# A change to a kernel

A Trainium2 kernel in raw Bass. Each change is traced through the code before it is run; then its result is given, and at the end why.

## The inputs

The reference program's inputs, by name, type and shape:

~~~text
x: float32 [4, 1024, 256]
ctx_1024: float32 [4, 77, 256]
_lenS2: int32 [4]
L0_attn_ln_w: float32 [256]
L0_attn_ln_b: float32 [256]
L0_attn_Wq: float32 [256, 256]
L0_attn_Wk: float32 [256, 256]
L0_attn_Wv: float32 [256, 512]
L0_attn_conv_q: float32 [256, 4]
L0_attn_conv_k: float32 [256, 4]
L0_attn_conv_v: float32 [512, 4]
L0_attn_Wb: float32 [256, 4]
L0_attn_Wa: float32 [256, 4]
L0_attn_A_log: float32 [4]
L0_attn_dt_bias: float32 [4]
L0_attn_Wg: float32 [256, 512]
L0_attn_norm_w: float32 [128]
L0_attn_Wo: float32 [512, 256]
L0_xattn_Wq: float32 [256, 1024]
L0_xattn_Wk: float32 [256, 1024]
L0_xattn_Wv: float32 [256, 1024]
L0_xattn_Wo: float32 [1024, 256]
L0_xattn_q_norm_w: float32 [64]
L0_xattn_k_norm_w: float32 [64]
L0_ffn_router_w: float32 [8, 256]
L0_ffn_gate_w: float32 [8, 256, 512]
L0_ffn_gate_b: float32 [8, 512]
L0_ffn_up_w: float32 [8, 256, 512]
L0_ffn_up_b: float32 [8, 512]
L0_ffn_down_w: float32 [8, 512, 256]
L0_ffn_down_b: float32 [8, 256]
~~~

## The kernel

This version passes the check below. Parts that the changes do not touch are left out, as marked.

~~~python
from contextlib import ExitStack, contextmanager
import numpy as np
import concourse.bass as bass
from concourse import mybir
P = 128
F32 = mybir.dt.float32
I32 = mybir.dt.int32
ALU = mybir.AluOpType
ACT = mybir.ActivationFunctionType
AX_X = mybir.AxisListType.X
BATCH, SEQ, D = 4, 1024, 256
KD = D // P
TILES = BATCH * SEQ // P
BLK = 4
BT = BLK * P
BLOCKS = TILES // BLK
H, HK, HV, TAPS = 4, 64, 128, 4
DK, DV = H * HK, H * HV
QKV = 2 * DK + DV
CHUNKS = SEQ // P
EPS = 1e-5
NORM_EPS = 1e-6
G_BETA, G_CUM, G_END, G_NEG, G_ALL = 0, H, 2 * H, 3 * H, 4 * H
GATES = 4 * H + 2
DECAY_FLOOR = -200.0
XH, XD, CTX = 16, 64, 77
XW = XH * XD
KC = CTX + CTX % 2
NE, FF = 8, 512
FK = FF // P
ENT = 4
FT = (TILES * P * 2) // P + NE - 1
REGION = TILES + 1
C_ID, C_LE, C_GT, C_GE, C_ONE = 0, P, 2 * P, 3 * P, 4 * P
HP = P // 2
# ... lines 36 to 39 left out
C_LT = C_BLK + 2
C_IOTA = C_LT + P
C_COL = C_IOTA + P
# ... lines 43 to 56 left out
        at = C_LEV + n * HP // 2
        c[:, at:at + HP // 2] = (r // (2 * s) == k[:, :HP // 2] // s) & (r % (2 * s) >= s)
    one, other = np.arange(256) // 16, np.arange(256) % 16
# ... lines 60 to 72 left out
def stage_semaphores(nc):
    taken = []
    def sem(name):
        taken.append(nc.alloc_semaphore(name=name))
        return taken[-1]
    yield sem
    nc.clear_and_free_semaphores(taken)
    nc.all_engine_barrier()
def project_stage(nc, a, s):
    with ExitStack() as ctx:
        sb = lambda n, shape: ctx.enter_context(nc.sbuf_tensor(n, shape, F32))
        bank = lambda n: ctx.enter_context(nc.psum_tensor(n, [P, 512], F32))
        sem = ctx.enter_context(stage_semaphores(nc))
# ... lines 86 to 89 left out
        con = s["con"]
# ... lines 91 to 97 left out
        eps = sb("eps1", [P, 2])
# ... lines 99 to 109 left out
        ss = sb("ss1", [P, BLK, 2 * H])
# ... lines 111 to 124 left out
        weights_in = sem("weights_in")
# ... lines 126 to 132 left out
        sd_done = sem("sd_done")
# ... lines 134 to 149 left out
        sq_done = sem("sq_done")
        ss_done = sem("ss_done")
        norm_sd = sem("norm_sd")
        norm_r = sem("norm_r")
        scaled = sem("scaled")
# ... lines 155 to 171 left out
        block = ctx.enter_context(nc.Block())
# ... lines 173 to 234 left out
        def _(pool):
            nc.gpsimd.memset(eps[:, 0:1], EPS).then_inc(consts_set, 1)
            nc.gpsimd.memset(eps[:, 1:2], NORM_EPS).then_inc(consts_set, 1)
            nc.gpsimd.memset(conv_in[0][:, :, 0:TAPS - 1], 0.0).then_inc(consts_set, 1)
            def squares(i):
                for b in range(2):
                    n = i * 2 + b
                    for k in range(2):
                        pool.wait_ge(tok_taken[0], n * (NCT // 2) + k + 1)
                        pool.wait_ge(tok_taken[1], n * (NCT // 2) + k + 1)
                        pool.wait_ge(ss_done, n)
                        part = tok[b][:, :, k * DK:(k + 1) * DK]
                        nc.gpsimd.tensor_tensor(sq[:, :, k * DK:(k + 1) * DK], part, part, ALU.mult
                                                ).then_inc(sq_done, 1)
                    if b == 0:
                        pool.wait_ge(proj_taken[0], n * (NCT // 2) + NCT // 2)
                        pool.wait_ge(proj_taken[1], n * (NCT // 2) + NCT // 2)
                        pool.wait_ge(conv_done, n * NCT)
                        ones = con[:, C_ONE:C_ONE + TAPS - 1].unsqueeze(1).broadcast_to([P, NCT, TAPS - 1])
                        nc.gpsimd.tensor_tensor(conv_in[1][:, :, 0:TAPS - 1], conv_in[0][:, :, BT:BT + TAPS - 1],
                                                ones, ALU.mult).then_inc(hist_set, 1)
                    pool.wait_ge(norm_r, n * 2 + 2)
                    v = view_heads(tok[b], 0, 2 * H, HK)
                    nc.gpsimd.tensor_tensor(v, v, rn[:].unsqueeze(3).broadcast_to([P, BLK, 2 * H, HK]),
                                            ALU.mult).then_inc(scaled, 1)
            pairs(pool, squares)
# ... lines 261 to 430 left out
        def _(dve):
# ... lines 432 to 502 left out
            def blocks(i):
                for b in range(2):
# ... lines 505 to 535 left out
                    nc.vector.reciprocal(rn[:], rn[:]).then_inc(norm_r, 1)
# ... lines 537 to 539 left out
                    logits_out(n + 1)
            pairs(dve, blocks)
            gates_end()
# ... lines 543 to 549 stand in the diff
        sp.dma_start(rows[HP * k:HP * k + HP], s["cum"].rearrange("(n t r) j -> n r t j", t=2, r=2)[tile, k].unsqueeze(0)
                     .broadcast_to([HP, 2, P])).then_inc(landed, 16)
    sp.dma_start(step[:], s["step"].rearrange("(n k) j -> n k j", k=H)[tile].unsqueeze(0).broadcast_to([P, H, P])
                 ).then_inc(landed, 16)
    sp.dma_start(keys[:], s["qkvg"][tile, :, 0:2 * DK]).then_inc(landed, 16)
def delta_stage(nc, a, s):
    with ExitStack() as ctx:
        sb = lambda n, shape: ctx.enter_context(nc.sbuf_tensor(n, shape, F32))
        sem = ctx.enter_context(stage_semaphores(nc))
        G, R, HALF = range(BATCH), range(2), range(2)
        per = lambda n, shape: [sb(f"{n}{b}", shape) for b in G]
        turn = lambda n, shape: [per(f"{n}{k}_", shape) for k in range(2)]
        con = s["con"]
# ... lines 563 to 574 stand in the diff
        Z = per("Z", [P, H, HP // 2])
        Z6 = U
        N16 = sb("N16", [P, LANE + B0])
        X16 = sb("X16", [P, LANE + B0])
        XT16 = sb("XT16", [P, LANE])
# ... lines 580 to 589 stand in the diff
        w = per("w", [P, H, P])
        u = per("u", [P, H, P])
        S = per("S", [P, 2, HV])
        ssum = per("ssum", [P, H])
        stats = per("stats2_", [P, 6])
        mv = per("mv2_", [P, 2])
        rstd = per("rstd2_", [P, 1])
# ... lines 597 to 602 stand in the diff
        B = [AB[k][:, 512:1024] for k in R]
        weights_in = sem("weights_in2")
        v_in = [sem(f"v_in{b}") for b in G]
        gx_in = [sem(f"gx_in{b}") for b in G]
        x1_out = [sem(f"x1_out{b}") for b in G]
        lane_out, n_in, img_set, u_out, t_out, u_in, t_in = [
            sem(f"d_{n}") for n in "lane_out n_in img_set u_out t_out u_in t_in".split()]
        names = ("set_up base_step base_done diag_done qkg_done ke_done late_done E_done qkT_done qkT_sb kk_half kk_done pk_done "
                 "qq_half qq_done pq_done z_done z_sb y_done y_sb x_done x_sb uf_sb "
                 "z6_done z6_sb y6_done u12_sb ks_done w_done u_done u_sb o_done s_done sq_done rs_sd rs_done "
                 "og_done ogT_done ogT_sb wo_done x_sum st_done mv_done sd_done r_done sh_done x1_done").split()
        (set_up, base_step, base_done, diag_done, qkg_done, ke_done, late_done, E_done, qkT_done, qkT_sb, kk_half, kk_done, pk_done,
         qq_half, qq_done, pq_done, z_done, z_sb, y_done, y_sb, x_done, x_sb, uf_sb,
# ... lines 616 to 621 stand in the diff
        half = lambda k: slice(HP * k, HP * k + HP)
        at = lambda c, b: c * BATCH + b + 1
        LEVS, SLOTS = (4, 5), 16
# ... lines 625 to 628 left out
        X_AT = {7: (4, G), 10: (5, FIRST), 11: (5, SECOND)}
        Z6_AT, Y6_AT = {12: FIRST, 13: SECOND}, {14: FIRST, 15: SECOND}
        flat = lambda t: t[:].rearrange("p k j -> p (k j)")
# ... lines 632 to 638 stand in the diff
                    due = [(k, n, n % 2, b) for k, n, b in sorted(due, reverse=True) if 0 <= n < CHUNKS]
                    for d in due:
                        tail(*d)
                    if 0 <= c + 1 < CHUNKS:
# ... lines 643 to 648 stand in the diff
                    if rest and 0 <= c + 2 < CHUNKS:
                        rest(f, c + 2)
        @block.sync
        def _(sp):
            sp.dma_start(w_o[:], a["L0_attn_Wo"].rearrange("(h p) n -> p h n", p=P)).then_inc(weights_in, 16)
            sp.dma_start(norm_w[:], a["L0_attn_norm_w"].rearrange("(p a) -> p a", a=1)).then_inc(weights_in, 16)
# ... lines 655 to 671 left out
            def inverses_out(c, k):
# ... lines 673 to 678 left out
                for n in range(NB):
                    part, lo = slice(n * B0, (n + 1) * B0), n % (NB // 2) * B0
# ... lines 681 to 695 left out
            def new(f, c, par):
# ... lines 697 to 713 left out
            def tail(f, c, par, b):
                if c + 1 == CHUNKS:
                    return
                if f == 1:
                    sp.wait_ge(w_done, at(c, b))
                    load_values(b, c + 1)
# ... lines 720 to 726 stand in the diff
                pool.wait_ge(qk_in[b], c * 80 + 80)
                if c:
                    pool.wait_ge(pq_done, at(c, b) - BATCH)
# ... lines 730 to 753 left out
            def new(f, c, par):
# ... lines 755 to 761 left out
            def tail(f, c, par, b):
# ... lines 763 to 766 left out
            nc.gpsimd.memset(eps[:], EPS).then_inc(set_up, 1)
            for t in (U_all, T_all):
                nc.gpsimd.memset(t[:], 0.0).then_inc(set_up, 1)
            for b in G:
                nc.gpsimd.memset(S[b][:], 0.0).then_inc(set_up, 1)
                for k in R:
# ... lines 773 to 779 stand in the diff
        def _(pe):
            def products(c, w, free, crossed, done):
                def round_of(pair, k):
                    for t in range(2):
                        for b, r in ((pair[0], k), (pair[1], 1 - k)):
                            rows = half(r)
# ... lines 786 to 794 left out
            def new(f, c, par):
# ... lines 796 to 810 left out
            def ready(f, c, par):
# ... lines 812 to 924 left out
            def tail(f, c, par, b):
# ... lines 926 to 930 left out
                    outputs(c, par, b)
                if f == 6:
                    gated_turned(c, b)
# ... lines 934 to 940 stand in the diff
                if f in (1, 2):
                    for b in (FIRST, SECOND)[f - 1]:
                        act.wait_ge(qkT_done, at(c, b))
                        if c:
                            act.wait_ge(qkg_done, at(c - 1, b))
                        nc.scalar.activation(flat(qkT[b]), M[b][:], ACT.Copy).then_inc(qkT_sb, 1)
            def ready(f, c, par):
# ... lines 948 to 962 left out
                if f in Y6_AT:
                    for b in Y6_AT[f]:
                        act.wait_ge(y6_done, at(c, b))
                        nc.scalar.activation(UF[par][b][0:HP, :, HP:P],
                                             M[b][0:HP, 0:4 * HP].rearrange("p (k j) -> p k j", k=H), ACT.Copy,
                                             scale=-1.0).then_inc(u12_sb, 1)
# ... lines 969 to 988 left out
            def normed(c, b):
                act.wait_ge(sh_done, at(c, b))
                nc.scalar.activation(x1t[b][:], x1t[b][:], ACT.Identity, bias=shift[b][:, 0:1],
                                     scale=rstd[b][:, 0:1]).then_inc(x1_done, 1)
            def tail(f, c, par, b):
# ... lines 994 to 997 left out
                if f == 6:
                    gated_out(c, b)
                if f == 8:
# ... lines 1001 to 1007 stand in the diff
                dve.wait_ge(qk_in[b], c * 80 + 80)
                dve.wait_ge(diag_done, at(c, b))
                nc.vector.tensor_tensor_scan(flat(E[b]), flat(step[b]), flat(E[b]), 0.0, ALU.mult, ALU.add
                                             ).then_inc(E_done, 1)
            steps = [0]
# ... lines 1013 to 1031 left out
            def each(v, m, left, right):
                shape = [P, m, m, m]
                for q in range(B0 // (2 * m)):
                    last = nc.vector.tensor_tensor(
                        v[:, q], left[:, q].unsqueeze(2).broadcast_to(shape),
                        right[:, q].rearrange("p j k -> p k j").unsqueeze(1).broadcast_to(shape), ALU.mult)
                return last
# ... lines 1039 to 1050 left out
            def new(f, c, par):
# ... lines 1052 to 1056 left out
            def rest(f, c):
# ... lines 1058 to 1139 left out
            def tail(f, c, par, b):
# ... lines 1141 to 1145 left out
                    residual(c, b)
                if f == 9:
                    norm_terms(c, b)
# ... lines 1149 to 1362 stand in the diff
        bank = lambda n: ctx.enter_context(nc.psum_tensor(n, [P, 512], F32))
        sem = ctx.enter_context(stage_semaphores(nc))
        T, R = range(BLK), range(2)
        XJ = XW // P
        KEYS = XH * CTX
        KCH = (KEYS + P - 1) // P
        SB_J = ((0, 3), (3, 6), (6, 8))
        TR_C = ((0, 4), (4, 8), (8, KCH))
# ... lines 1371 to 1373 left out
        con = s["con"]
        late, last = s["late"][:], s["last"][:]
        QN, XN, WN, VN = XJ * BT, KD * BT, KD * XW, KCH * D
        w_q = last[:, QN:QN + WN].rearrange("p (c n) -> p c n", c=KD)
        w_r = sb("w_r", [P, KD, NE])
        eps = sb("eps4", [P, 2])
        xq = late[:, 2 * QN + XN:2 * QN + XN + BLK * D].rearrange("p (t d) -> p t d", t=BLK)
        xr = sb("xr4", [P, BLK, D])
        kT = two("kT4_", [P, XJ, 2, KC])
        vw = [last[:, QN + WN:QN + WN + VN].rearrange("p (c d) -> p c d", d=D), sb("vw4_1", [P, KCH, D])]
        madd = two("madd4_", [P, CTX])
# ... lines 1385 to 1387 left out
        ss = sb("ss4", [P, BT])
# ... lines 1389 to 1419 left out
        S = [bank(f"xS{k}") for k in range(3)]
        TB = [bank(f"xT{k}") for k in R]
        Q, X, O = bank("xQ"), bank("xX"), bank("xO")
# ... lines 1423 to 1430 left out
        block = ctx.enter_context(nc.Block())
# ... lines 1432 to 1987 left out
def expert_stage(nc, a, s):
    with ExitStack() as ctx:
        sb = lambda n, shape, dt=F32: ctx.enter_context(nc.sbuf_tensor(n, shape, dt))
        bank = lambda n: ctx.enter_context(nc.psum_tensor(n, [P, 512], F32))
        sem = ctx.enter_context(stage_semaphores(nc))
        R, Q, W = range(4), range(2), range(8)
# ... lines 1994 to 1996 left out
        rows = [sb(f"rows6_{q}", [P, ENT]) for q in W]
# ... lines 1998 to 2016 left out
        block = ctx.enter_context(nc.Block())
# ... lines 2018 to 2021 left out
        def _(sp):
            for j in range(FT):
                q = j % 8
                if j >= 8:
                    sp.wait_ge(o_done, j - 7)
                r = sp.value_load(tile_r[0:1, j:j + 1], min_val=0, max_val=NE * REGION - 1)
                sp.dma_start(rows[q][:], lists[bass.ds(r, 1)].rearrange("n p c -> (n p) c")).then_inc(rows_in[q], 16)
# ... lines 2029 to 2188 left out
def final_stage(nc, a, s, out):
    with ExitStack() as ctx:
        sb = lambda n, shape, dt=F32: ctx.enter_context(nc.sbuf_tensor(n, shape, dt))
        sem = ctx.enter_context(stage_semaphores(nc))
        N, T = range(BLOCKS), range(BLK)
# ... lines 2194 to 2200 left out
        eps = sb("eps7", [P, 1])
        y_in = sems("y_in")
        set_up, st_done, mv_done, sd_done, r_done, sh_done, z_sum, z_done, z_out = [
            sem(f"f_{n}") for n in "set_up st_done mv_done sd_done r_done sh_done z_sum z_done z_out".split()]
        y_v = s["y"][0:2 * TILES].rearrange("(k n t) p d -> k n p t d", k=2, t=BLK)
        out_v = out.rearrange("b (c t p) d -> (b c) p t d", p=P, t=BLK)
        block = ctx.enter_context(nc.Block())
        @block.sync
        def _(sp):
            for n in N:
                if n >= 4:
                    sp.wait_ge(z_sum, n - 3)
                for k in range(2):
                    sp.dma_start(y[n % 4][:, k], y_v[k, n]).then_inc(y_in[n], 16)
            sp.wait_ge(z_out, 16 * BLOCKS)
        @block.gpsimd
        def _(pool):
            nc.gpsimd.memset(eps[:], EPS).then_inc(set_up, 1)
        @block.scalar
        def _(act):
            act.wait_ge(set_up, 1)
            def finish(n):
                act.wait_ge(sh_done, n + 1)
                for t in T:
                    last = nc.scalar.activation(z[n][:, t, :], z[n][:, t, :], ACT.Identity, bias=shift[n][:, t:t + 1],
                                                scale=rstd[n][:, t:t + 1])
                last.then_inc(z_done, 1)
                act.wait_ge(z_done, n + 1)
                act.dma_start(out_v[n], z[n][:]).then_inc(z_out, 16)
            for n in N:
                act.wait_ge(mv_done, n + 1)
                nc.scalar.activation(rstd[n][:], mv[n][:, :, 1], ACT.Sqrt, bias=eps[:, 0:1]).then_inc(sd_done, 1)
                if n:
                    finish(n - 1)
            finish(BLOCKS - 1)
        @block.vector
        def _(dve):
            def norm_terms(n):
                dve.wait_ge(sd_done, n + 1)
                nc.vector.reciprocal(rstd[n][:], rstd[n][:]).then_inc(r_done, 1)
                dve.wait_ge(r_done, n + 1)
                nc.vector.scalar_tensor_tensor(shift[n][:], mv[n][:, :, 0], -1.0, rstd[n][:], ALU.mult, ALU.mult
                                               ).then_inc(sh_done, 1)
            for n in N:
                dve.wait_ge(y_in[n], 32)
                nc.vector.tensor_tensor(z[n][:], y[n % 4][:, 0], y[n % 4][:, 1], ALU.add).then_inc(z_sum, 1)
                dve.wait_ge(z_sum, n + 1)
                for t in T:
                    nc.vector.bn_stats(stats[n][:, t, :], z[n][:, t, :]).then_inc(st_done, 1)
                dve.wait_ge(st_done, n * BLK + BLK)
                for t in T:
                    ag = nc.vector.bn_aggr(mv[n][:, t, :], stats[n][:, t, :])
                ag.then_inc(mv_done, 1)
                if n:
                    norm_terms(n - 1)
            norm_terms(BLOCKS - 1)
def build(nc, a, out):
# ... lines 2258 to 2273 left out
    with ExitStack() as kept, stage_semaphores(nc) as sem:
        sb = lambda n, shape, dt=F32: kept.enter_context(nc.sbuf_tensor(n, shape, dt))
        s["con"] = sb("con", [P, C_N])
# ... lines 2277 to 2288 stand in the diff
            s["late"] = ex("late", [P, NE * FK * D + NE * D])
            s["w_d"] = s["late"][:, 0:NE * FK * D].rearrange("p (e k d) -> p e k d", e=NE, k=FK)
            s["b_d"] = s["late"][:, NE * FK * D:NE * FK * D + NE * D].rearrange("p (e d) -> p e d", e=NE)
# ... lines 2292 to 2316 left out
~~~

## The check

Each version is built for the chip and then run in the instruction-level simulator with its race detector on. The run must end, and the outputs must be finite and agree with the reference within bounds. A version can fail by a data race, a semaphore race, a deadlock, NaN or inf, wrong values, a read of memory that it has not written, or a refusal by the build. The simulator fills memory that was never written with NaN and refuses most reads of bytes that still belong to an earlier tile.

## Change 1, to the kernel above

~~~diff
--- before.py
+++ after.py
@@ -543,7 +543,7 @@
 def first_scores(sp, s):
     tables, rows, steps, keys, landed = s["first"]
     for b in range(BATCH):
-        load_scores(sp, s, b * CHUNKS, tables[b], rows[b], steps[b], keys[b], landed[b])
+        load_scores(sp, s, b * CHUNKS, tables[b], rows[:, b], steps[:, b * H:(b + 1) * H], keys[:, b], landed[b])
 def load_scores(sp, s, tile, table, rows, step, keys, landed):
     sp.dma_start(table[:], s["gb"][tile]).then_inc(landed, 16)
     for k in range(2):
@@ -563,12 +563,13 @@
         w_o = sb("w_o", [P, H, D])
         norm_w = sb("norm_w", [P, 1])
         eps = sb("eps2", [P, 1])
-        gbt, grow, step, qk, qk_in = s["first"]
-        E = per("E", [P, H, P])
-        qkT = per("qkT", [P, 4, P])
         UNITS, B0 = BATCH * H, 16
         NB, LANE = P // B0, B0 * B0
         of_batch = lambda t: [t[:, b * H:(b + 1) * H, :] for b in G]
+        gbt, grow_all, step_all, qk_all, qk_in = s["first"]
+        grow, qk, step = [grow_all[:, b] for b in G], [qk_all[:, b] for b in G], of_batch(step_all)
+        E_all, qkT_all = sb("E", [P, UNITS, P]), sb("qkT", [P, UNITS, P])
+        E, qkT = of_batch(E_all), of_batch(qkT_all)
         PK_all = [sb(f"PK{k}_", [P, UNITS, P]) for k in range(2)]
         U_all, T_all = sb("U", [P, UNITS, HP]), sb("T", [P, UNITS, HP])
         PK, U, T = [of_batch(t) for t in PK_all], of_batch(U_all), of_batch(T_all)
@@ -580,10 +581,13 @@
         V16 = sb("V16", [P, B0 * B0 * B0 // 8])
         W16 = sb("W16", [P, HP])
         late = turn("late", [P, 2])
-        qkgT = turn("qkgT", [P, 4, P])
-        PQ = turn("PQ", [P, H, P])
-        UF = turn("UF", [P, H, P])
-        ke = turn("ke", [P, DK])
+        ROW = UNITS * P
+        even = sb("even", [P, 4 * ROW])
+        even_part = lambda k: of_batch(even[:, k * ROW:(k + 1) * ROW].rearrange("p (u j) -> p u j", j=P))
+        qkgT = [even_part(0), per("qkgT1_", [P, 4, P])]
+        PQ = [even_part(1), per("PQ1_", [P, H, P])]
+        UF = [even_part(2), per("UF1_", [P, H, P])]
+        ke = [[even[:, 3 * ROW + b * DK:3 * ROW + (b + 1) * DK] for b in G], per("ke1_", [P, DK])]
         vb = per("vb", [P, DV])
         gt = per("gt", [P, DV])
         xr = per("xr", [P, D])
@@ -597,6 +601,28 @@
         shift = per("shift2_", [P, 1])
         x1t = per("x1t", [P, D])
         og, ogT = w, u
+        XJ, PAIRS = XW // P, XW // P // 2
+        cx = grow_all[:].rearrange("p b k j -> p b (k j)")
+        w_k = qk_all[:].rearrange("p b n -> p (b n)").rearrange("p (k n) -> p k n", k=KD)
+        w_v = step_all[:].rearrange("p u j -> p (u j)").rearrange("p (k n) -> p k n", k=KD)
+        xw_o = E_all[:].rearrange("p u j -> p (u j)").rearrange("p (k n) -> p k n", k=XJ)
+        cxT = U_all[:].rearrange("p u j -> p (u j)")[:, 0:KD * BATCH * CTX].rearrange("p (k b j) -> p k b j", k=KD, b=BATCH)
+        k_sq = T_all[:].rearrange("p u j -> p (u j)")
+        k_sb = [PK_all[b // 2][:].rearrange("p u j -> p (u j)")[:, b % 2 * XW:(b % 2 + 1) * XW] for b in G]
+        v_some = qkT_all[:].rearrange("p u j -> p (u j)")
+        v_rest = sb("vT3", [P, 2 * BATCH * CTX])
+        vT = [(v_some[:, j * BATCH * CTX:(j + 1) * BATCH * CTX] if j < XJ - 2 else
+               v_rest[:, (j - XJ + 2) * BATCH * CTX:(j - XJ + 3) * BATCH * CTX]) for j in range(XJ)]
+        vw = [even[:, k * 2 * ROW:(k + 1) * 2 * ROW].rearrange("p (h d) -> p h d", d=D) for k in R]
+        kT = [t[:].rearrange("p b n -> p (b n)")[:, 0:XJ * 2 * KC].rearrange("p (j r c) -> p j r c", j=XJ, r=2)
+              for t in (qk_all, step_all)]
+        ss = per("ss3_", [P, XH])
+        nw = sb("xnw", [P, 2])
+        ctx_len = ctx.enter_context(nc.sbuf_tensor("ctx_len", [P, BATCH], I32))
+        len_f = sb("len_f", [P, BATCH])
+        valid = sb("valid", [P, BATCH])
+        madd = sb("madd3", [P, BATCH, CTX])
+        blank = sb("blank3", [P, NE * REGION, ENT])
         M = [ctx.enter_context(nc.psum_tensor(f"psM{b}", [P, 512], F32)) for b in G]
         AB = [ctx.enter_context(nc.psum_tensor(f"psAB{k}", [P, 1024], F32)) for k in R]
         A = [AB[k][:, 0:512] for k in R]
@@ -616,6 +642,13 @@
          z6_done, z6_sb, y6_done, u12_sb, ks_done, w_done, u_done, u_sb, o_done, s_done, sq_done, rs_sd, rs_done,
          og_done, ogT_done, ogT_sb, wo_done, x_sum, st_done, mv_done, sd_done, r_done, sh_done, x1_done) = [
             sem(f"d_{n}") for n in names]
+        (cx_in, cw_in, wv_in, nw_done, cxT_done, cxT_sb, k_done, vT_done, k_out, ksq_done, ss_done, ksd_done, kr_done, rm_done,
+         len_done, valid_done, m_half, madd_done, k_scaled, kT_set, kT_done, kT_sb, vT_sb, vw_done, vw_low, vw_high,
+         kT_out, vw_out, madd_out, blank_out, blank_set) = [
+            sem(f"c_{n}") for n in
+            ("cx_in cw_in wv_in nw_done cxT_done cxT_sb k_done vT_done k_out ksq_done ss_done ksd_done kr_done rm_done "
+             "len_done valid_done m_half madd_done k_scaled kT_set kT_done kT_sb vT_sb vw_done vw_low vw_high "
+             "kT_out vw_out madd_out blank_out blank_set").split()]
         block = ctx.enter_context(nc.Block())
         head = lambda slot: 2 * (slot % 2) + slot // 2
         ident = con[:, C_ID:C_ID + P]
@@ -632,7 +665,17 @@
         lanes, image = s["lanes"], s["image"]
         def left(t, lev):
             return t.rearrange("p k (m w j) -> p k m w j", w=2, j=2 ** lev)[:, :, :, 0, :]
-        def run(new, ready, tail, after=None, rest=None):
+        KEYS_AT = {1: 0, 3: 1, 5: 2, 7: 3}
+        VALUES_AT = {2: (0, 1), 4: (2, 3), 6: (4, 5), 8: (6, 7)}
+        VT_AT = {3: (0, 1), 5: (2, 3), 7: (4, 5), 9: (6, 7)}
+        SUMS_AT, ROOTS_AT, SCALED_AT = {2: 0, 4: 1, 6: 2, 8: 3}, {3: 0, 5: 1, 7: 2, 9: 3}, {4: 0, 6: 1, 8: 2, 10: 3}
+        TURNED_AT = {9: 0, 10: 1, 11: 2, 12: 3}
+        VW_AT = {9: (0,), 10: (1,), 11: (2,), 12: (3,), 13: (4, 5), 14: (6, 7), 15: (8, 9), 16: (10, 11), 17: (12, 13),
+                 18: (14, 15)}
+        VW_OUT_AT = {12: 0, 14: 1, 16: 2, 18: 3}
+        vw_banks = lambda t: (M[2], M[3]) if t < PAIRS or t % 2 else (M[0], M[1])
+        whole = at(CHUNKS - 1, BATCH - 1)
+        def run(new, ready, tail, after=None, rest=None, context=None):
             for c in range(-2, CHUNKS + 1):
                 for f in range(SLOTS):
                     due = [((f - 4 * b) % SLOTS, c - (f < 4 * b), b) for b in G]
@@ -643,6 +686,8 @@
                         ready(f, c + 1, (c + 1) % 2)
                     if 0 <= c + 2 < CHUNKS:
                         new(f, c + 2, c % 2)
+                    if context and c >= CHUNKS - 2:
+                        context((c - CHUNKS + 1) * SLOTS + f)
                     for d in due:
                         if after:
                             after(*d)
@@ -720,7 +765,43 @@
                 if f == 8:
                     sp.wait_ge(x_sum, at(c, b))
                     load_gates(b, c + 1)
-            run(new, lambda f, c, par: None, tail)
+            def context(k):
+                if k == 3 - SLOTS:
+                    for b in G:
+                        sp.wait_ge(qkg_done, at(CHUNKS - 1, b))
+                        sp.wait_ge(ke_done, at(CHUNKS - 1, b))
+                    sp.wait_ge(qkT_done, whole)
+                    sp.wait_ge(E_done, whole)
+                    sp.wait_ge(pq_done, whole)
+                    sp.dma_start(cx[0:CTX], a["ctx_1024"].rearrange("b p d -> p b d")).then_inc(cx_in, 16)
+                    sp.dma_start(w_k, a["L0_xattn_Wk"].rearrange("(k p) n -> p k n", p=P)).then_inc(cw_in, 16)
+                    sp.dma_start(ctx_len[:], a["_lenS2"].rearrange("(a b) -> a b", a=1).broadcast_to([P, BATCH])
+                                 ).then_inc(cw_in, 16)
+                    for k, n in enumerate((a["L0_xattn_q_norm_w"], a["L0_xattn_k_norm_w"])):
+                        for r in R:
+                            sp.dma_start(nw[r * XD:(r + 1) * XD, k:k + 1], n.rearrange("(p a) -> p a", a=1)
+                                         ).then_inc(cw_in, 16)
+                    sp.dma_start(w_v, a["L0_xattn_Wv"].rearrange("(k p) n -> p k n", p=P)).then_inc(wv_in, 16)
+                    sp.dma_start(xw_o, a["L0_xattn_Wo"].rearrange("(k p) n -> p k n", p=P)).then_inc(wv_in, 16)
+                if k == 2:
+                    sp.wait_ge(madd_done, 1)
+                    sp.dma_start(s["madd"].rearrange("b p c -> p b c"), madd[:]).then_inc(madd_out, 16)
+                    sp.wait_ge(blank_set, 3)
+                    sp.dma_start(s["list"].rearrange("(p n) c -> p n c", p=P), blank[:]).then_inc(blank_out, 16)
+                if k in TURNED_AT:
+                    b = TURNED_AT[k]
+                    sp.wait_ge(kT_sb, 2 * b + 2)
+                    sp.dma_start(s["kT"][b], kT[b % 2]).then_inc(kT_out, 16)
+                if k in VW_OUT_AT:
+                    b = VW_OUT_AT[k]
+                    sp.wait_ge(vw_low, PAIRS * (b + 1))
+                    sp.wait_ge(vw_high, PAIRS * (b + 1))
+                    sp.dma_start(s["vw"][b].rearrange("(h k) d -> k h d", k=CTX), vw[b % 2][0:CTX]).then_inc(vw_out, 16)
+            run(new, lambda f, c, par: None, tail, context=context)
+            sp.wait_ge(madd_out, 16)
+            sp.wait_ge(blank_out, 16)
+            sp.wait_ge(kT_out, 16 * BATCH)
+            sp.wait_ge(vw_out, 16 * BATCH)
         @block.gpsimd
         def _(pool):
             def diagonal(c, b):
@@ -773,7 +854,18 @@
                     nc.gpsimd.memset(UF[k][b][:], 0.0).then_inc(set_up, 1)
             for b in G:
                 key_ends(0, b, 0)
-            run(new, lambda f, c, par: None, tail)
+            def context(k):
+                if k == 0:
+                    nc.gpsimd.memset(blank[:], 0.0).then_inc(blank_set, 1)
+                    pool.wait_ge(blank_set, 1)
+                    nc.gpsimd.tensor_scalar(blank[:, :, 1], con[:, C_COL:C_COL + 1].broadcast_to([P, NE * REGION]),
+                                            float(2 * TILES * P), None, ALU.add).then_inc(blank_set, 1)
+                    nc.gpsimd.tensor_scalar(blank[:, :, 2], con[:, C_COL:C_COL + 1].broadcast_to([P, NE * REGION]), 0.0,
+                                            None, ALU.add).then_inc(blank_set, 1)
+                if k in (8, 9):
+                    pool.wait_ge(*((k_done, BATCH) if k == 8 else (vT_done, XJ)))
+                    nc.gpsimd.memset(kT[k - 8], 0.0).then_inc(kT_set, 1)
+            run(new, lambda f, c, par: None, tail, context=context)
             for b in G:
                 pool.wait_ge(x1_out[b], 16 * CHUNKS)
         @block.tensor
@@ -934,7 +1026,67 @@
             def after(f, c, par, b):
                 if f == 6:
                     projected(c, b)
-            run(new, ready, tail, after)
+            def keys(b):
+                pe.wait_ge(*((k_out, 2 * b) if b else (cxT_sb, 2)))
+                for h in R:
+                    for c in range(KD):
+                        mm = pe.matmul(M[h][0:CTX, :], cxT[:, c, b, :], w_k[:, c, h * 512:(h + 1) * 512],
+                                       start=c == 0, stop=c == KD - 1)
+                mm.then_inc(k_done, 1)
+            def values(j):
+                if j >= 2:
+                    pe.wait_ge(vT_sb, j - 1)
+                for c in range(KD):
+                    mm = pe.matmul(M[2 + j % 2][:, 0:BATCH * CTX], w_v[:, c, j * P:(j + 1) * P],
+                                   cxT[:, c].rearrange("p b k -> p (b k)"), start=c == 0, stop=c == KD - 1)
+                mm.then_inc(vT_done, 1)
+            def keys_turned(b):
+                pe.wait_ge(k_scaled, b + 1)
+                if b:
+                    pe.wait_ge(kT_sb, 2 * b)
+                for j in range(XJ):
+                    mm = pe.transpose(M[j // 4][:, (j % 4) * P:(j % 4) * P + CTX],
+                                      k_sb[b][0:CTX, j * P:(j + 1) * P], con[0:CTX, C_ID:C_ID + CTX])
+                mm.then_inc(kT_done, 1)
+            def values_out(t):
+                b, m = divmod(t, PAIRS)
+                if t == 0:
+                    pe.wait_ge(vT_sb, XJ)
+                elif t == PAIRS:
+                    pe.wait_ge(kT_sb, 2 * BATCH)
+                else:
+                    pe.wait_ge(vw_low, t if t < PAIRS else t - 1)
+                    pe.wait_ge(vw_high, t if t < PAIRS else t - 1)
+                for k in R:
+                    j = 2 * m + k
+                    for r in R:
+                        mm = pe.matmul(vw_banks(t)[r][0:CTX, k * D:(k + 1) * D],
+                                       vT[j][r * XD:(r + 1) * XD, b * CTX:(b + 1) * CTX], xw_o[r * XD:(r + 1) * XD, j, :],
+                                       start=True, stop=True)
+                mm.then_inc(vw_done, 1)
+            def context(k):
+                if k == 0:
+                    pe.wait_ge(cx_in, 16)
+                    pe.wait_ge(u12_sb, whole)
+                    for b in G:
+                        for c in range(KD):
+                            lo = ((b % 2) * KD + c) * P
+                            mm = pe.transpose(M[b // 2][:, lo:lo + CTX], cx[0:CTX, b, c * P:(c + 1) * P],
+                                              con[0:CTX, C_ID:C_ID + CTX])
+                        if b % 2:
+                            mm.then_inc(cxT_done, 1)
+                    pe.wait_ge(cw_in, 16 * 6)
+                if k in KEYS_AT:
+                    keys(KEYS_AT[k])
+                if k == 2:
+                    pe.wait_ge(wv_in, 32)
+                for j in VALUES_AT.get(k, ()):
+                    values(j)
+                if k in TURNED_AT:
+                    keys_turned(TURNED_AT[k])
+                for t in VW_AT.get(k, ()):
+                    values_out(t)
+            run(new, ready, tail, after, context=context)
         @block.scalar
         def _(act):
             def new(f, c, par):
@@ -1001,7 +1153,51 @@
                     deviations(c, b)
                 if f == 10:
                     normed(c, b)
-            run(new, ready, tail)
+            def context(k):
+                if k == 0:
+                    act.wait_ge(nw_done, 1)
+                    for h in R:
+                        act.wait_ge(cxT_done, h + 1)
+                        nc.scalar.activation(cxT[:, :, 2 * h:2 * h + 2].rearrange("p c b j -> p b c j"),
+                                             M[h][:].rearrange("p (b c j) -> p b c j", b=2, c=KD)[:, :, :, 0:CTX],
+                                             ACT.Copy).then_inc(cxT_sb, 1)
+                if k in KEYS_AT:
+                    b = KEYS_AT[k]
+                    act.wait_ge(k_done, b + 1)
+                    for h in R:
+                        nc.scalar.activation(k_sb[b][0:CTX, h * 512:(h + 1) * 512], M[h][0:CTX, :], ACT.Copy
+                                             ).then_inc(k_out, 1)
+                    act.wait_ge(k_out, 2 * b + 2)
+                    if b:
+                        act.wait_ge(ss_done, b)
+                    nc.scalar.activation(k_sq[0:CTX, :], k_sb[b][0:CTX, :], ACT.Square).then_inc(ksq_done, 1)
+                if k in ROOTS_AT:
+                    b = ROOTS_AT[k]
+                    act.wait_ge(ss_done, b + 1)
+                    nc.scalar.activation(ss[b][0:CTX, :], ss[b][0:CTX, :], ACT.Sqrt, bias=eps[0:CTX, 0:1], scale=1.0 / XD
+                                         ).then_inc(ksd_done, 1)
+                if k in TURNED_AT:
+                    b = TURNED_AT[k]
+                    act.wait_ge(kT_done, b + 1)
+                    act.wait_ge(kT_set, 2)
+                    if b >= 2:
+                        act.wait_ge(kT_out, 16 * (b - 1))
+                    for h in R:
+                        for r in R:
+                            rows = slice(r * XD, (r + 1) * XD)
+                            y = nc.scalar.activation(kT[b % 2][rows, 4 * h:4 * h + 4, r, 0:CTX],
+                                                     M[h][rows, :].rearrange("p (c j) -> p c j", c=4)[:, :, 0:CTX],
+                                                     ACT.Copy, scale=nw[rows, 0:1])
+                        y.then_inc(kT_sb, 1)
+                for t in VW_AT.get(k, ()):
+                    b, m = divmod(t, PAIRS)
+                    act.wait_ge(vw_done, t + 1)
+                    if b >= 2 and m == 0:
+                        act.wait_ge(vw_out, 16 * (b - 1))
+                    nc.scalar.activation(vw[b % 2][0:CTX, 4 * m:4 * m + 3:2, :],
+                                         vw_banks(t)[0][0:CTX, :].rearrange("p (k d) -> p k d", d=D), ACT.Copy
+                                         ).then_inc(vw_low, 1)
+            run(new, ready, tail, context=context)
         @block.vector
         def _(dve):
             def decays(c, b):
@@ -1149,214 +1345,47 @@
             def after(f, c, par, b):
                 if f == 3:
                     gated(c, b)
-            run(new, ready, tail, after, rest)
-def context_stage(nc, a, s):
-    with ExitStack() as ctx:
-        sb = lambda n, shape: ctx.enter_context(nc.sbuf_tensor(n, shape, F32))
-        bank = lambda n: ctx.enter_context(nc.psum_tensor(n, [P, 512], F32))
-        sem = ctx.enter_context(stage_semaphores(nc))
-        XJ = XW // P
-        G = range(BATCH)
-        per = lambda n, shape: [sb(f"{n}{b}", shape) for b in G]
-        con = s["con"]
-        w_k = sb("xw_k", [P, KD, XW])
-        w_v = sb("xw_v", [P, KD, XW])
-        w_o = sb("xw_o", [P, XJ, D])
-        nw = sb("xnw", [P, 2])
-        eps = sb("eps3", [P, 1])
-        cx = sb("cx", [P, BATCH, D])
-        cxT = sb("cxT", [P, KD, BATCH, CTX])
-        k_sb = per("k_sb", [P, XW])
-        k_sq = sb("k_sq", [P, XW])
-        vT = sb("vT3", [P, XJ, BATCH, CTX])
-        vw = per("vw3_", [P, XH, D])
-        ss = per("ss3_", [P, XH])
-        kT = per("kT3_", [P, XJ, 2, KC])
-        ctx_len = ctx.enter_context(nc.sbuf_tensor("ctx_len", [P, BATCH], I32))
-        len_f = sb("len_f", [P, BATCH])
-        valid = sb("valid", [P, BATCH])
-        madd = sb("madd3", [P, BATCH, CTX])
-        blank = sb("blank3", [P, NE * REGION, ENT])
-        ps_c = [bank(f"ps_c{h}") for h in range(2)]
-        ps_k = [bank(f"ps_k{h}") for h in range(2)]
-        ps_v = [bank(f"ps_v{h}") for h in range(2)]
-        ps_kT = [bank(f"ps_kT{h}") for h in range(2)]
-        (ctx_in, weights_in, wv_in, set_up, nw_done, cxT_done, cxT_sb, k_done, vT_done, k_out, sq_done, ss_done,
-         sd_done, r_done, rm_done, len_done, valid_done, m_half, madd_done, k_scaled, kT_done, kT_sb, vT_sb,
-         vw_done, vw_low, vw_high, stored, blank_set) = [
-            sem(f"c_{n}") for n in
-            ("ctx_in weights_in wv_in set_up nw_done cxT_done cxT_sb k_done vT_done k_out sq_done ss_done sd_done "
-             "r_done rm_done len_done valid_done m_half madd_done k_scaled kT_done kT_sb vT_sb vw_done vw_low vw_high "
-             "stored blank_set").split()]
-        block = ctx.enter_context(nc.Block())
-        PAIRS = XJ // 2
-        def vw_banks(b, m):
-            return (ps_c, ps_v)[(b * PAIRS + m) % 2]
-        @block.sync
-        def _(sp):
-            sp.dma_start(cx[0:CTX], a["ctx_1024"].rearrange("b p d -> p b d")).then_inc(ctx_in, 16)
-            sp.dma_start(w_k[:], a["L0_xattn_Wk"].rearrange("(k p) n -> p k n", p=P)).then_inc(weights_in, 16)
-            sp.dma_start(ctx_len[:], a["_lenS2"].rearrange("(a b) -> a b", a=1).broadcast_to([P, BATCH])
-                         ).then_inc(weights_in, 16)
-            for k, w in enumerate((a["L0_xattn_q_norm_w"], a["L0_xattn_k_norm_w"])):
-                for r in range(2):
-                    sp.dma_start(nw[r * XD:(r + 1) * XD, k:k + 1], w.rearrange("(p a) -> p a", a=1)
-                                 ).then_inc(weights_in, 16)
-            sp.dma_start(w_v[:], a["L0_xattn_Wv"].rearrange("(k p) n -> p k n", p=P)).then_inc(wv_in, 16)
-            sp.dma_start(w_o[:], a["L0_xattn_Wo"].rearrange("(k p) n -> p k n", p=P)).then_inc(wv_in, 16)
-            sp.wait_ge(madd_done, 1)
-            sp.dma_start(s["madd"].rearrange("b p c -> p b c"), madd[:]).then_inc(stored, 16)
-            sp.wait_ge(blank_set, 3)
-            sp.dma_start(s["list"].rearrange("(p n) c -> p n c", p=P), blank[:]).then_inc(stored, 16)
-            for b in G:
-                sp.wait_ge(kT_sb, 2 * b + 2)
-                sp.dma_start(s["kT"][b], kT[b][:]).then_inc(stored, 16)
-                sp.wait_ge(vw_low, PAIRS * (b + 1))
-                sp.wait_ge(vw_high, PAIRS * (b + 1))
-                sp.dma_start(s["vw"][b].rearrange("(h k) d -> k h d", k=CTX), vw[b][0:CTX]).then_inc(stored, 16)
-            sp.wait_ge(stored, 16 * (2 + 2 * BATCH))
-        @block.gpsimd
-        def _(pool):
-            nc.gpsimd.memset(eps[:], EPS).then_inc(set_up, 1)
-            for b in G:
-                nc.gpsimd.memset(kT[b][:], 0.0).then_inc(set_up, 1)
-            nc.gpsimd.memset(blank[:], 0.0).then_inc(blank_set, 1)
-            pool.wait_ge(blank_set, 1)
-            nc.gpsimd.tensor_scalar(blank[:, :, 1], con[:, C_COL:C_COL + 1].broadcast_to([P, NE * REGION]),
-                                    float(2 * TILES * P), None, ALU.add).then_inc(blank_set, 1)
-            nc.gpsimd.tensor_scalar(blank[:, :, 2], con[:, C_COL:C_COL + 1].broadcast_to([P, NE * REGION]), 0.0, None,
-                                    ALU.add).then_inc(blank_set, 1)
-        @block.tensor
-        def _(pe):
-            pe.wait_ge(ctx_in, 16)
-            for b in G:
-                for c in range(KD):
-                    lo = ((b % 2) * KD + c) * P
-                    mm = pe.transpose(ps_c[b // 2][:, lo:lo + CTX], cx[0:CTX, b, c * P:(c + 1) * P],
-                                      con[0:CTX, C_ID:C_ID + CTX])
-                if b % 2:
-                    mm.then_inc(cxT_done, 1)
-            pe.wait_ge(weights_in, 16 * 6)
-            pe.wait_ge(cxT_sb, 2)
-            def values(j):
-                if j >= 2:
-                    pe.wait_ge(vT_sb, j - 1)
-                for c in range(KD):
-                    mm = pe.matmul(ps_v[j % 2][:, 0:BATCH * CTX], w_v[:, c, j * P:(j + 1) * P],
-                                   cxT[:, c].rearrange("p b k -> p (b k)"), start=c == 0, stop=c == KD - 1)
-                mm.then_inc(vT_done, 1)
-            def keys_turned(b):
-                pe.wait_ge(k_scaled, b + 1)
-                if b:
-                    pe.wait_ge(kT_sb, 2 * b)
-                for j in range(XJ):
-                    mm = pe.transpose(ps_kT[j // 4][:, (j % 4) * P:(j % 4) * P + CTX],
-                                      k_sb[b][0:CTX, j * P:(j + 1) * P], con[0:CTX, C_ID:C_ID + CTX])
-                mm.then_inc(kT_done, 1)
-            def values_out(b, m):
-                turn = b * PAIRS + m
-                if turn >= 2:
-                    pe.wait_ge(vw_low, turn - 1)
-                    pe.wait_ge(vw_high, turn - 1)
-                for k in range(2):
-                    j = 2 * m + k
-                    for r in range(2):
-                        mm = pe.matmul(vw_banks(b, m)[r][0:CTX, k * D:(k + 1) * D],
-                                       vT[r * XD:(r + 1) * XD, j, b, :], w_o[r * XD:(r + 1) * XD, j, :],
-                                       start=True, stop=True)
-                mm.then_inc(vw_done, 1)
-            for b in G:
-                if b:
-                    pe.wait_ge(k_out, 2 * b)
-                for h in range(2):
-                    for c in range(KD):
-                        mm = pe.matmul(ps_k[h][0:CTX, :], cxT[:, c, b, :], w_k[:, c, h * 512:(h + 1) * 512],
-                                       start=c == 0, stop=c == KD - 1)
-                mm.then_inc(k_done, 1)
-                if b == 0:
-                    pe.wait_ge(wv_in, 32)
-                values(2 * b)
-                values(2 * b + 1)
-            pe.wait_ge(vT_sb, XJ)
-            for b in G:
-                keys_turned(b)
-                for m in range(PAIRS):
-                    values_out(b, m)
-        @block.scalar
-        def _(act):
-            act.wait_ge(set_up, 1 + BATCH)
-            act.wait_ge(nw_done, 1)
-            for h in range(2):
-                act.wait_ge(cxT_done, h + 1)
-                nc.scalar.activation(cxT[:, :, 2 * h:2 * h + 2].rearrange("p c b j -> p b c j"),
-                                     ps_c[h][:].rearrange("p (b c j) -> p b c j", b=2, c=KD)[:, :, :, 0:CTX],
-                                     ACT.Copy).then_inc(cxT_sb, 1)
-            for b in G:
-                act.wait_ge(k_done, b + 1)
-                for h in range(2):
-                    nc.scalar.activation(k_sb[b][0:CTX, h * 512:(h + 1) * 512], ps_k[h][0:CTX, :], ACT.Copy
-                                         ).then_inc(k_out, 1)
-                act.wait_ge(k_out, 2 * b + 2)
-                if b:
-                    act.wait_ge(ss_done, b)
-                nc.scalar.activation(k_sq[0:CTX, :], k_sb[b][0:CTX, :], ACT.Square).then_inc(sq_done, 1)
-            for b in G:
-                act.wait_ge(ss_done, b + 1)
-                nc.scalar.activation(ss[b][0:CTX, :], ss[b][0:CTX, :], ACT.Sqrt, bias=eps[0:CTX, 0:1], scale=1.0 / XD
-                                     ).then_inc(sd_done, 1)
-            for b in G:
-                act.wait_ge(kT_done, b + 1)
-                for h in range(2):
-                    for r in range(2):
-                        rows = slice(r * XD, (r + 1) * XD)
-                        y = nc.scalar.activation(kT[b][rows, 4 * h:4 * h + 4, r, 0:CTX],
-                                                 ps_kT[h][rows, :].rearrange("p (c j) -> p c j", c=4)[:, :, 0:CTX],
-                                                 ACT.Copy, scale=nw[rows, 0:1])
-                    y.then_inc(kT_sb, 1)
-                for m in range(PAIRS):
-                    act.wait_ge(vw_done, b * PAIRS + m + 1)
-                    nc.scalar.activation(vw[b][0:CTX, 4 * m:4 * m + 3:2, :],
-                                         vw_banks(b, m)[0][0:CTX, :].rearrange("p (k d) -> p k d", d=D), ACT.Copy
-                                         ).then_inc(vw_low, 1)
-        @block.vector
-        def _(dve):
-            dve.wait_ge(weights_in, 16 * 6)
-            nc.vector.tensor_tensor(nw[:, 0:1], nw[:, 0:1], nw[:, 1:2], ALU.mult).then_inc(nw_done, 1)
-            nc.vector.tensor_scalar(len_f[:], ctx_len[:], 1.0, None, ALU.mult).then_inc(len_done, 1)
-            dve.wait_ge(len_done, 1)
-            nc.vector.tensor_tensor(valid[:], con[:, C_COL:C_COL + 1].broadcast_to([P, BATCH]), len_f[:], ALU.is_lt
-                                    ).then_inc(valid_done, 1)
-            for b in G:
-                nc.vector.tensor_scalar(madd[:, b], con[:, C_IOTA:C_IOTA + CTX], len_f[:, b:b + 1], None, ALU.is_lt
-                                        ).then_inc(m_half, 1)
-            dve.wait_ge(m_half, BATCH)
-            nc.vector.tensor_scalar(madd[:], madd[:], -1.0, 1e30, ALU.add, ALU.mult).then_inc(madd_done, 1)
-            dve.wait_ge(valid_done, 1)
-            def scaled(b):
-                dve.wait_ge(sd_done, b + 1)
-                nc.vector.reciprocal(ss[b][0:CTX, :], ss[b][0:CTX, :]).then_inc(r_done, 1)
-                dve.wait_ge(r_done, b + 1)
-                nc.vector.tensor_scalar(ss[b][0:CTX, :], ss[b][0:CTX, :], valid[0:CTX, b:b + 1], None, ALU.mult
-                                        ).then_inc(rm_done, 1)
-                dve.wait_ge(rm_done, b + 1)
-                v = k_sb[b][0:CTX, :].rearrange("p (h d) -> p h d", d=XD)
-                nc.vector.tensor_tensor(v, v, ss[b][0:CTX, :].unsqueeze(2).broadcast_to([CTX, XH, XD]), ALU.mult
-                                        ).then_inc(k_scaled, 1)
-            for b in G:
-                for j in (2 * b, 2 * b + 1):
+            def context(k):
+                if k == -2:
+                    dve.wait_ge(cw_in, 16 * 6)
+                    nc.vector.tensor_tensor(nw[:, 0:1], nw[:, 0:1], nw[:, 1:2], ALU.mult).then_inc(nw_done, 1)
+                    nc.vector.tensor_scalar(len_f[:], ctx_len[:], 1.0, None, ALU.mult).then_inc(len_done, 1)
+                    dve.wait_ge(len_done, 1)
+                    nc.vector.tensor_tensor(valid[:], con[:, C_COL:C_COL + 1].broadcast_to([P, BATCH]), len_f[:], ALU.is_lt
+                                            ).then_inc(valid_done, 1)
+                    for b in G:
+                        nc.vector.tensor_scalar(madd[:, b], con[:, C_IOTA:C_IOTA + CTX], len_f[:, b:b + 1], None, ALU.is_lt
+                                                ).then_inc(m_half, 1)
+                    dve.wait_ge(m_half, BATCH)
+                    nc.vector.tensor_scalar(madd[:], madd[:], -1.0, 1e30, ALU.add, ALU.mult).then_inc(madd_done, 1)
+                    dve.wait_ge(valid_done, 1)
+                for j in VT_AT.get(k, ()):
                     dve.wait_ge(vT_done, j + 1)
-                    nc.vector.tensor_copy(vT[:, j].rearrange("p b k -> p (b k)"), ps_v[j % 2][:, 0:BATCH * CTX]
-                                          ).then_inc(vT_sb, 1)
-                dve.wait_ge(sq_done, b + 1)
-                nc.vector.tensor_reduce(ss[b][0:CTX, :], k_sq[0:CTX, :].rearrange("p (h d) -> p h d", d=XD), AX_X,
-                                        ALU.add).then_inc(ss_done, 1)
-            for b in G:
-                scaled(b)
-                for m in range(PAIRS):
-                    dve.wait_ge(vw_done, b * PAIRS + m + 1)
-                    nc.vector.tensor_copy(vw[b][0:CTX, 4 * m + 1:4 * m + 4:2, :],
-                                          vw_banks(b, m)[1][0:CTX, :].rearrange("p (k d) -> p k d", d=D)
-                                          ).then_inc(vw_high, 1)
+                    nc.vector.tensor_copy(vT[j], M[2 + j % 2][:, 0:BATCH * CTX]).then_inc(vT_sb, 1)
+                if k in SUMS_AT:
+                    b = SUMS_AT[k]
+                    dve.wait_ge(ksq_done, b + 1)
+                    nc.vector.tensor_reduce(ss[b][0:CTX, :], k_sq[0:CTX, :].rearrange("p (h d) -> p h d", d=XD), AX_X,
+                                            ALU.add).then_inc(ss_done, 1)
+                if k in SCALED_AT:
+                    b = SCALED_AT[k]
+                    dve.wait_ge(ksd_done, b + 1)
+                    nc.vector.reciprocal(ss[b][0:CTX, :], ss[b][0:CTX, :]).then_inc(kr_done, 1)
+                    dve.wait_ge(kr_done, b + 1)
+                    nc.vector.tensor_scalar(ss[b][0:CTX, :], ss[b][0:CTX, :], valid[0:CTX, b:b + 1], None, ALU.mult
+                                            ).then_inc(rm_done, 1)
+                    dve.wait_ge(rm_done, b + 1)
+                    v = k_sb[b][0:CTX, :].rearrange("p (h d) -> p h d", d=XD)
+                    nc.vector.tensor_tensor(v, v, ss[b][0:CTX, :].unsqueeze(2).broadcast_to([CTX, XH, XD]), ALU.mult
+                                            ).then_inc(k_scaled, 1)
+                for t in VW_AT.get(k, ()):
+                    b, m = divmod(t, PAIRS)
+                    dve.wait_ge(vw_done, t + 1)
+                    if b >= 2 and m == 0:
+                        dve.wait_ge(vw_out, 16 * (b - 1))
+                    nc.vector.tensor_copy(vw[b % 2][0:CTX, 4 * m + 1:4 * m + 4:2, :],
+                                          vw_banks(t)[1][0:CTX, :].rearrange("p (k d) -> p k d", d=D)).then_inc(vw_high, 1)
+            run(new, ready, tail, after, rest, context)
 def cross_stage(nc, a, s):
     with ExitStack() as ctx:
         sb = lambda n, shape: ctx.enter_context(nc.sbuf_tensor(n, shape, F32))
@@ -2277,12 +2306,12 @@
         s["tile_e"] = sb("tile_e", [P, FT], I32)
         s["tile_r"] = sb("tile_r", [P, FT], I32)
         with ExitStack() as first:
-            each = lambda n, shape: [first.enter_context(nc.sbuf_tensor(f"{n}{b}", shape, F32)) for b in range(BATCH)]
-            s["first"] = (each("gbt", [P, GATES]), each("grow", [P, 2, P]), each("step", [P, H, P]),
-                          each("qk", [P, 2 * DK]), [sem(f"qk_in{b}") for b in range(BATCH)])
+            one = lambda n, shape: first.enter_context(nc.sbuf_tensor(n, shape, F32))
+            s["first"] = ([one(f"gbt{b}", [P, GATES]) for b in range(BATCH)], one("grows", [P, BATCH, 2, P]),
+                          one("steps", [P, BATCH * H, P]), one("qks", [P, BATCH, 2 * DK]),
+                          [sem(f"qk_in{b}") for b in range(BATCH)])
             project_stage(nc, a, s)
             delta_stage(nc, a, s)
-        context_stage(nc, a, s)
         with ExitStack() as experts:
             ex = lambda n, shape, dt=F32: experts.enter_context(nc.sbuf_tensor(n, shape, dt))
             s["w_gu"] = ex("w_gu", [P, NE, KD, 2 * FF])
~~~

### Trace

1. The hunks, in order.
- `first_scores`: passes slices of merged tensors `rows[:, b]`, `steps[:, b*H:..]`, `keys[:, b]`.
- Delta buffers: `grow`, `qk`, `step`, `E`, `qkT` become views of one tensor each. `even` [P, 8192] holds the parity-0 `qkgT`, `PQ`, `UF`, `ke`.
- Overlays: `cx` on `grow_all`, `w_k` and `kT[0]` on `qk_all`, `w_v` and `kT[1]` on `step_all`, `xw_o` on `E_all`, `cxT` on `U_all`, `k_sq` on `T_all`, `k_sb` on `PK_all`, `vT` on `qkT_all` plus `v_rest`, `vw` on `even`.
- 31 semaphores `c_*`, schedule tables, and a `context` hook in `run`.
- SP, Pool, PE, ACT and DVE each get `context(k)`; `context_stage` and its PSUM banks go, and its matmuls use `M[0..3]`.
- `build`: merged `first` tensors, no `context_stage` call.

2. Hook range. `if context and c >= CHUNKS - 2: context((c - CHUNKS + 1) * SLOTS + f)` gives k = -16..-1 at c=6, 0..15 at c=7, 16..31 at c=8. The tables use -13, -2 and 0..18, so every entry is called once per engine.

3. Sizes. `cx` is 4 x 256 floats, equal to `grow_all`. `w_k` is 2 x 1024 = 2048, equal to `qk_all`. `cxT` needs 616 of 1024. `vT` needs 6 x 308 = 1848 of 2048, with 616 in `v_rest`. `kT` needs 8*2*78 = 1248 of 2048. Each `vw` half is 16 x 256 = 4096 = 2*ROW. All fit. In delta the new private tensors are small (`blank` 4224 B, `v_rest` 2464 B, `madd` 1232 B), and the total cannot be formed.

4. Shadowed name: SP's `for k, n in enumerate(...)` overwrites `k`. After the loop k is 1, and 1 is neither 2 nor in `TURNED_AT` nor `VW_OUT_AT`, so the rest of that call does nothing.

5. Are the bytes under the first loads free? At k=-13 SP waits for `qkg_done` and `ke_done` of chunk 7 for each b, and for `qkT_done`, `E_done`, `pq_done` at `whole`. These cover the consumers of `grow`, `qk`, `step` and `E` that can be read off the printed lines. The other readers are left out. `w_k` is needed by `keys`, after `cw_in` 96: one `w_k`, one `ctx_len`, four `nw` loads make six. That is a full count, as is `wv_in` 32.

6. `U_all`, `T_all`, `PK_all`: PE waits `u12_sb` at `whole` before the `cx` transposes. `Z6 = U` feeds y6, and `u12_sb` follows `y6_done`, so those PE reads are finished before ACT writes `cxT` (after `cxT_done`), `k_sb` and `k_sq` (after `k_done`).

7. `vw` on parity-0 buffers. `vw[0]` is first written at k=9, after `vw_done`. PE issues that matmul after chunk 6's products in program order, and MATMULs complete in program order, so PE reads of `qkgT[0]`, `PQ[0]` precede. With `UF[0]` and `ke[0]` under `vw[1]` (t=4, k=13) the same holds.

8. `kT` zeroing: Pool waits `k_done` 4 before zeroing `qk_all` (end of `w_k`) and `vT_done` 8 before zeroing `step_all` (end of `w_v`). ACT waits `kT_set` 2. Closed.

9. Banks M0/M1 between `keys(3)` (k=7) and `keys_turned(0)` (k=9). ACT reads both in the `k_out` copies. `keys_turned(0)` waits `k_scaled` 1 only, and its `kT_sb` wait is skipped for b=0. `k_scaled` 1 comes from DVE slot 4 and says nothing about `k_out` 8. The `values(7)` wait, `vT_sb` 6, comes from DVE slot 7, before DVE's `ksq_done` 4 wait at slot 8. So no printed context wait orders these transposes behind the copies. The old code had separate banks `ps_kT`. The PE tail calls of slots 8 and 9 run in between and may wait on later ACT or DVE increments, but those lines (926 to 930 and the helpers) are left out. This stays a possible bank race, not a shown one.

10. M2/M3: `values_out(0)` waits `vT_sb` 8. For t=1..3 the waits are `vw_low` and `vw_high` at t. t=4 moves to M0/M1 behind `kT_sb` 8. t=5 uses M2/M3 and waits for 4, which covers t=3. t=6 waits for 5, covering t=4. These hold.

11. Reuse of `kT[b % 2]`, two slots for four batches. ACT: `if b >= 2: act.wait_ge(kT_out, 16 * (b - 1))`. SP: `sp.dma_start(s["kT"][b], kT[b % 2]).then_inc(kT_out, 16)` at k=9..12. Run by hand:
- b=0: ACT brings `kT_sb` to 2, SP issues store 0.
- b=1: ACT brings `kT_sb` to 4, SP issues store 1. SP waits only for `kT_sb`, never for `kT_out`, so store 0 may still be in flight.
- b=2: ACT waits `kT_out` >= 16, then overwrites `kT[0]`, which store 0 reads.

12. Can 16 be reached without store 0 having finished? Both stores increment the one `kT_out`. The Trainium skill's DMA page states that completion is not FIFO per issuing engine, and that two DMAs in flight on one semaphore can pass a wait before the earlier one has landed, so it asks for one semaphore per in-flight slot. Parts of both can supply 16. Nothing makes ACT's k=11 wait come before store 1 is issued: ACT's own `kT_sb` 4 at k=10 releases it. So the wait can be met by different increments.

13. Does another wait close it? ACT at k=11 also waits `kT_done` 3 and `kT_set` 2. `kT_done` 3 hangs on `k_scaled` 3 and `kT_sb` 4. None involves a store's completion. SP first waits a total, `kT_out` 64, after `run`. Not closed. For b=3 the wait is 32 while store 2 may also be in flight: the same fault.

14. `vw_out` has the same form. SP issues store 0 at k=12 and store 1 at k=14 with no wait on `vw_out` between; ACT and DVE at t=8 (k=15) wait `vw_out` >= 16 and overwrite `vw[0]`. The old code had four `kT` and four `vw` buffers and only one total wait, `stored`, so it had no such partial wait. Elsewhere the kernel has one semaphore per slot for `rows_in[q]`, and one per block for `y_in[n]`.

15. Semaphore count: roughly 70 plus 31 in this stage, under the 256 on the core, of which some are reserved. DVE's k=-2 wait on `cw_in` follows SP's k=-13 loads, and no cycle appears in the printed lines.

16. Weighing. The bank question of step 9 would come earlier in the run but rests on unprinted tail waits. The partial waits on `kT_out` and `vw_out` with two stores in flight are plain in the printed lines and do not depend on values. The forecast is that the run is stopped by a semaphore race at ACT's `kT_out` wait, with a data race on M0/M1 or `kT[0]` as the second possibility.

Verdict before the run: it fails with a semaphore race (chance of passing: 24 in 100).

### Result

The version failed with a data race.

~~~text
PsumBankConflict: PSUM bank conflict (core 0): PE WRITE(psM0) and the earlier Activation READ(psM0) both use PSUM bank 0, partitions 0-31, and nothing orders them: the earlier instruction is Activation instruction #739 and engine PE is only synchronized with Activation instructions through #738.
Prior Instruction I-7751 : ACT Activation wait:S[c_k_done]>=4 out=[dt.float32@PK1__set+1024:[[2048, 77], [1, 512]]] in=[dt.float32@psM0_set:[[512, 77], [1, 512]], 0, 1, 0] func=ActivationFunctionType.Copy  update:S[c_k_out]++1
Current Instruction I-6731 :  PE Matmult wait:S[c_k_scaled]>=1 out=[dt.float32@psM0_set:[[512, 128], [1, 77]]] in=[dt.float32@con_set:[[1611, 77], [1, 77]], dt.float32@PK0__set:[[2048, 77], [1, 128]]] start_tensor_calc=True stop_tensor_calc=True is_transpose=True tile_size=(128, 128) tile_position=(0, 0) 
~~~

## Trying a fix

Step 9 names this fault: the PE write to `psM0` is `keys_turned(0)`, waiting `c_k_scaled` 1; Activation instruction #739 is the first of `keys(3)`'s two `k_out` copies. The partial waits on `kT_out` and `vw_out` in steps 11 to 14 are mended too.

~~~diff
--- before.py
+++ after.py
@@ -792,4 +792,6 @@
                     b = TURNED_AT[k]
                     sp.wait_ge(kT_sb, 2 * b + 2)
+                    if b:
+                        sp.wait_ge(kT_out, 16 * b)
                     sp.dma_start(s["kT"][b], kT[b % 2]).then_inc(kT_out, 16)
                 if k in VW_OUT_AT:
@@ -797,4 +799,6 @@
                     sp.wait_ge(vw_low, PAIRS * (b + 1))
                     sp.wait_ge(vw_high, PAIRS * (b + 1))
+                    if b:
+                        sp.wait_ge(vw_out, 16 * b)
                     sp.dma_start(s["vw"][b].rearrange("(h k) d -> k h d", k=CTX), vw[b % 2][0:CTX]).then_inc(vw_out, 16)
             run(new, lambda f, c, par: None, tail, context=context)
@@ -1045,4 +1049,6 @@
                 if b:
                     pe.wait_ge(kT_sb, 2 * b)
+                else:
+                    pe.wait_ge(k_out, 2 * BATCH)
                 for j in range(XJ):
                     mm = pe.transpose(M[j // 4][:, (j % 4) * P:(j % 4) * P + CTX],
~~~

`k_out` 8 covers both copies of all four batches before M0 and M1 are rewritten. Each store now follows the completion of the one before it, so a partial count can only mean the earlier stores. The new waits rest on increments from slot 7 or from already issued stores, so no cycle arises, and no memory is added. The remaining risk is a further overlay fault resting on left-out tail lines. Chance of passing: 77 in 100.

The patched version passed the check.

The run bears out the `k_out` wait, and the message is gone. The patched version was not run on a chip. `k_out` 8 cures the bank fault. It adds one small order beyond what the reuse needs: the transposes into M0 also wait for the copy out of M1. The store waits were not tested alone. They give up the overlap of successive `kT` stores and of successive `vw` stores. One semaphore per slot, as in `rows_in[q]`, would keep it.

## Why change 1 failed

The deciding rule is in the Trainium skill's PSUM page: two engines on one bank and quadrant need ordering. In the kernel before the change, separate `ps_kT` banks kept the two apart.

A chip would be exposed too. A PE write overlapping the ACT read raises `PSUM_COLLISION` and spoils the read, and an early write replaces keys not yet copied. Whether hardware timing overlaps them is not run.

The trace in hindsight. Step 9 found the very pair: "`keys_turned(0)` waits `k_scaled` 1 only". It then set the finding aside as "a possible bank race, not a shown one", and step 16 ranked it below the `kT_out` wait. The assumption was that delta tail waits in slots 8 and 9 might order the copies. The message settles this: PE was synchronized with Activation only through #738, so no left-out wait covered the copy #739.

The printed code favoured the opposite ranking. The neighbouring handoff, `keys(b)` with `k_out` at `2 * b`, shows the wait that this reuse needed. Slot 9 also comes before slot 11, where ACT meets `kT_out`.

Steps 11 to 14, on `kT_out` and `vw_out`, agree with the Trainium skill's DMA page: stores in flight that share a semaphore can meet a partial wait. The message does not test them, because the run stopped earlier. The patched version does not have that fault: SP waits for 16 * b before it issues store b, so the later increments come after those that ACT and DVE count. Whether the checker would have objected without these waits is not run.

To carry over. When a stage's private PSUM banks are replaced by shared ones, check the first trip of each new user against the last reader of the previous use. A branch such as `if b:` that skips the wait on trip 0 is safe only if something else, such as an earlier wait on the same engine, already orders that trip behind that reader.
